# A change to a kernel

A Trainium2 kernel in raw Bass. Each change is traced through the code before it is run; then its result is given, and at the end why.

## The inputs

From the reference program:

~~~python
kernel_name = 'mk_seq_preln_d1_jaxref_r8_94be7d'
_drawn_inputs = setup_inputs
def setup_inputs(seed: int=0):
    np.random.seed(seed)
    _w = jnp.asarray
    def _L0_attn_setup():
        import jax, jax.numpy as jnp
        import numpy as np
        D_MODEL = 128
        NUM_HEADS = 16
        DEPTH = D_MODEL // NUM_HEADS
        def _split_heads(t, B, S):
            return t.reshape(B, S, NUM_HEADS, DEPTH).transpose(0, 2, 1, 3)
        key = jax.random.key(seed)
        ks = jax.random.split(key, 5)
        B, S = (2, 256)
        scale = 1.0 / np.sqrt(D_MODEL)
        return {'x': jax.random.normal(ks[0], (B, S, D_MODEL), dtype=jnp.float32), 'wq': jax.random.normal(ks[1], (D_MODEL, D_MODEL), dtype=jnp.float32) * scale, 'wk': jax.random.normal(ks[2], (D_MODEL, D_MODEL), dtype=jnp.float32) * scale, 'wv': jax.random.normal(ks[3], (D_MODEL, D_MODEL), dtype=jnp.float32) * scale, 'wo': jax.random.normal(ks[4], (D_MODEL, D_MODEL), dtype=jnp.float32) * scale, 'bo': jnp.zeros((D_MODEL,), dtype=jnp.float32)}
    _L0_attn_in = _L0_attn_setup()
    def _L0_ffn_setup():
        import jax, jax.numpy as jnp
        import numpy as np
        TOP_K = 2
        def _mlp(x, w_fc, w_proj):
            return jnp.square(jax.nn.relu(x @ w_fc.T)) @ w_proj.T
        key = jax.random.key(seed)
        ks = jax.random.split(key, 6)
        B, S, D, E = (4, 256, 128, 8)
        d_ff = 4 * D
        x = jax.random.normal(ks[0], (B, S, D), dtype=jnp.float32)
        router_w = jax.random.normal(ks[1], (E, D), dtype=jnp.float32) * 0.02
        w_fc = jax.random.normal(ks[2], (E, d_ff, D), dtype=jnp.float32) * 0.02
        w_proj = jax.random.normal(ks[3], (E, D, d_ff), dtype=jnp.float32) * 0.02
        shared_fc = jax.random.normal(ks[4], (d_ff, D), dtype=jnp.float32) * 0.02
        shared_proj = jax.random.normal(ks[5], (D, d_ff), dtype=jnp.float32) * 0.02
        return {'x': x, 'router_w': router_w, 'w_fc': w_fc, 'w_proj': w_proj, 'shared_fc': shared_fc, 'shared_proj': shared_proj}
    _L0_ffn_in = _L0_ffn_setup()
    _d = {'L0_attn_x': _L0_attn_in['x'], 'L0_attn_wq': _L0_attn_in['wq'], 'L0_attn_wk': _L0_attn_in['wk'], 'L0_attn_wv': _L0_attn_in['wv'], 'L0_attn_wo': _L0_attn_in['wo'], 'L0_attn_bo': _L0_attn_in['bo'], 'L0_ffn_router_w': _L0_ffn_in['router_w'], 'L0_ffn_w_fc': _L0_ffn_in['w_fc'], 'L0_ffn_w_proj': _L0_ffn_in['w_proj'], 'L0_ffn_shared_fc': _L0_ffn_in['shared_fc'], 'L0_ffn_shared_proj': _L0_ffn_in['shared_proj']}
    _x0 = _d['L0_attn_x']
    _d['L0_attn_x'] = jax.random.normal(jax.random.fold_in(jax.random.key(seed), 1), (32, 256, 128), dtype=_x0.dtype)
    del _x0
    return _d
def setup_inputs(seed=0):
    import zlib
    import numpy as np
    out = dict(_drawn_inputs(seed))
    spreads = {'L0_attn_bo': (0.0, 0.1)}
    factors = {'L0_ffn_router_w': 3.234, 'L0_ffn_w_fc': 3.116, 'L0_ffn_w_proj': 2.854}
    for name, (base, spread) in spreads.items():
        noise = np.random.default_rng([zlib.crc32(name.encode()), seed]).standard_normal(out[name].shape)
        drawn = base * np.exp(spread * noise) if base else spread * noise
        out[name] = jnp.asarray(drawn.astype(out[name].dtype))
    for name, factor in factors.items():
        out[name] = (out[name] * factor).astype(out[name].dtype)
    return out
~~~

## The kernel

This version passes the check below. Parts that the changes do not touch are left out, as marked.

~~~python
import concourse.bass as bass
from concourse import mybir
from contextlib import ExitStack
F32 = mybir.dt.float32
BF16 = mybir.dt.bfloat16
I32 = mybir.dt.int32
ALU = mybir.AluOpType
ACT = mybir.ActivationFunctionType
AX = mybir.AxisListType
P = 128
TILE = 512
EPS = 1e-5
U = 4
class Batch:
# ... lines 15 to 21 left out
    def on(self):
        return self.i is not None or 0 <= self.c < self.total
    def mod(self, m):
        return self.c % m
    def times(self, k, n=0):
        return k * self.c + n if self.i is None else self.i * (k * self.unroll) + (k * self.c + n)
    def turn(self, m, k, n=0):
        return k * (self.c // m) + n if self.i is None else self.i * (k * (self.unroll // m)) + (k * (self.c // m) + n)
def wait(eng, sem, value):
    if isinstance(value, int) and value <= 0:
        return
    eng.wait_ge(sem, value)
SHARED_USES = [("xnT", 2), ("v", 1), ("mT", -1), ("xn2T", -4), ("concT", -3), ("wo", -3)]
def shared_use(t, name):
    at = [n for n, _ in SHARED_USES].index(name)
    def before(step, upto):
        return sum(0 <= s + d < t.total for s in range(-U, step) for _, d in SHARED_USES) + sum(
            0 <= step + d < t.total for _, d in SHARED_USES[:upto])
    if t.i is None:
        return before(t.c, at)
# ... lines 42 to 49 stand in the diff
    G = H // 4
    VW = 32
    PARTS = 3
    KR = PARTS * PARTS * DH
    KS = 96
    KM = KS + PARTS
    SCALE = float(DH) ** -0.5
    NT = B * QB
    FIRST, LOOPED = -3, U
    TURNS = (B - 4 - U) // U
    LAST = B + 4
    STORED = 16 * (1 + PARTS)
    STACKED = 16 * (PARTS + 1)
    with ExitStack() as ctx:
        def sb(name, shape, dt=F32):
            return ctx.enter_context(nc.sbuf_tensor(name, shape, dt))
        def ps(name, shape):
            return ctx.enter_context(nc.psum_tensor(name, shape, F32))
        def sem(name):
            return ctx.enter_context(nc.semaphore(name))
        ident = sb("ident", [P, P])
        minus_half = sb("minus_half", [P, QB])
# ... lines 72 to 77 stand in the diff
        centred1 = sb("centred1", [P, QB, D])
        rstd1 = sb("rstd1", [P, QB])
        xn1 = sb("xn1", [P, 2, QB, D])
        xnT = sb("xnT", [D, 2, S])
        qk_parts = sb("qk_parts", [P, 2, PARTS, 2, S], BF16)
        qk_rest = sb("qk_rest", [P, 2, S])
        q_stack = sb("q_stack", [KM, U, H, S], BF16)
        k_stack = sb("k_stack", [KM, U, H, S], BF16)
# ... lines 86 to 92 left out
        mT = sb("mT", [PARTS * H, S], BF16)
        probs = sb("probs", [P, 8, QB, S])
        o_sb = sb("o_sb", [P, 2, G, S])
        rden = sb("rden", [P, H])
        conc = sb("conc", [P, QB, H, DH])
        concT = sb("concT", [D, S])
        x_res = sb("x_res", [P, 2, QB, D])
        xb = sb("xb", [P, QB, D])
        x1 = sb("x1", [P, 2, QB, D])
        stats2 = sb("stats2", [P, QB, 6])
        mv2 = sb("mv2", [P, 2, QB, 2])
# ... lines 104 to 114 stand in the diff
        ps_shared = ps("ps_shared", [P, 512])
        ps_shared_bf = ps_shared[:, :].bitcast(BF16)
        consts_loaded = sem("consts_loaded")
        consts_ready = sem("consts_ready")
        half_ready = sem("half_ready")
# ... lines 120 to 145 left out
        pv_done = sem("pv_done")
        o_ready = sem("o_ready")
# ... lines 148 to 156 left out
        no_rows_ready = sem("no_rows_ready")
        slots_filled = sem("slots_filled")
        stats2_done = sem("stats2_done")
        mv2_ready = sem("mv2_ready")
# ... lines 161 to 166 stand in the diff
        x_rows = x.rearrange("b s d -> (b s) d")
        out_rows = out
        def x_batch(row):
            rows = x_rows[bass.ds(row, S), :]
            return rows.rearrange("(q p) d -> p q d", p=P)
        def steps(eng, step):
            for c in range(FIRST, LOOPED):
                step(Batch(None, c, B))
            with eng.Fori(0, TURNS) as i:
                for c in range(LOOPED, LOOPED + U):
                    step(Batch(i, c, B))
            for c in range(LOOPED + U * TURNS, LAST + 1):
                step(Batch(None, c, B))
# ... lines 180 to 186 stand in the diff
            for n in range(U):
                for stack in (q_stack, k_stack):
                    sp.dma_start(stack[KR:KS, n, :, :].rearrange("p h t -> p (h t)"),
                                 filler[:, 0:1, :].broadcast_to([P, (KS - KR) * H * S // P // P, P])
                                 ).then_inc(rows_filled, 16)
                sp.dma_start(k_stack[KS:KM, n, :, :].rearrange("p h t -> p (h t)"),
                             filler[0:96, 1:2, :].broadcast_to([96, PARTS * H * S // P // 96, P])
                             ).then_inc(rows_filled, 16)
            def fill_slots(tile):
                sp.dma_start(slot_rows[bass.ds(tile, TILE), :].rearrange("(q p) d -> p q d", p=P),
                             no_rows[:, :, :]).then_inc(slots_filled, 16)
            sp.wait_ge(no_rows_ready, 2)
            sp.dma_start(out[B * S:B * S + TILE, :].rearrange("(q p) d -> p q d", p=P),
                         no_rows[:, :, 0:D]).then_inc(slots_filled, 16)
            for n in range(LAST + 1 - FIRST, TILES):
                fill_slots(n * TILE)
            def step(t):
# ... lines 204 to 206 left out
                if t.i is not None or t.c - FIRST < TILES:
# ... lines 208 to 219 left out
                if t.c == FIRST and t.i is None:
                    sp.dma_start(x_in[:, 0, :, :], x_batch(0)).then_inc(x_loaded[0], 16)
                if b.on:
                    wait(sp, xn1_ready, b.times(1, -1))
                    sp.dma_start(x_in[:, b.mod(2), :, :], x_batch(b.times(S))).then_inc(x_loaded[b.mod(2)], 16)
                b = t - 2
                if b.on:
                    wait(sp, xb_ready, b.times(1, -1))
                    sp.dma_start(x_res[:, b.mod(2), :, :], x_batch(b.times(S))).then_inc(xres_loaded[b.mod(2)], 16)
                b = t - 4
                if b.on:
                    wait(sp, stats2_done, b.times(1, 1))
                    sp.dma_start(out_rows[bass.ds(b.times(S), S), :].rearrange("(q p) d -> p q d", p=P),
                                 x1[:, b.mod(2), :, :]).then_inc(x1_stored[b.mod(2)], 16)
                b = t - 1
                if b.on:
                    wait(sp, shared_free, shared_after(t, "mT"))
# ... lines 237 to 247 left out
            sp.wait_ge(slots_filled, 16 * (1 + TILES))
            for n in range(2):
                sp.wait_ge(x1_stored[n], 16 * (B // 2))
        @block.gpsimd
        def _(pool):
            pool.memset(ident[:, :], 0.0).then_inc(consts_ready, 1)
            pool.wait_ge(consts_ready, 1)
            pool.affine_select(out=ident[:, :], in_=ident[:, :], compare_op=ALU.not_equal, fill=1.0, base=0,
                               pattern=[[-1, P]], channel_multiplier=1).then_inc(consts_ready, 1)
# ... lines 257 to 260 left out
            pool.memset(no_rows[:, :, :], 0.0).then_inc(no_rows_ready, 1)
            pool.wait_ge(no_rows_ready, 1)
            pool.iota(no_rows[:, :, D + 1].bitcast(I32), pattern=[[P, TILE // P]], base=B * S,
                      channel_multiplier=1).then_inc(no_rows_ready, 1)
# ... lines 265 to 271 stand in the diff
                                   mv[:, b.mod(2), :, 0:1].broadcast_to([P, QB, D]), ALU.subtract).then_inc(chain, 1)
                wait(pool, chain, b.times(3, 1))
                pool.tensor_tensor(rs[:, :], rs[:, :], minus_half[:, :], ALU.pow).then_inc(chain, 1)
                wait(pool, chain, b.times(3, 3))
                return pool.tensor_tensor(out_, centred[:, :, :], rs[:, :].unsqueeze(2).broadcast_to([P, QB, D]),
                                          ALU.mult)
            def step(t):
                b = t - 3
                if b.on:
                    wait(pool, xres_loaded[b.mod(2)], b.turn(2, 16, 16))
                    wait(pool, stats2_done, b.times(1))
                    for q in range(QB):
                        last = pool.tensor_tensor(xb[:, q, :], x_res[:, b.mod(2), q, :], bo_sb[:, :], ALU.add)
                    last.then_inc(xb_ready, 1)
# ... lines 286 to 301 left out
                    wait(pool, rows_kept, b.times(1))
                    normalise(mv2, centred2, rstd2, xn2[:, :, :], x1[:, b.mod(2), :, :],
                              rstd2_steps, b).then_inc(xn2_ready, 1)
            steps(pool, step)
# ... lines 306 to 312 stand in the diff
                b = t + 2
                wait(pe, shared_free, shared_use(t, "xnT"))
                wait(pe, xn1_ready, b.times(1, 1))
                for q in range(QB):
                    last = pe.transpose(ps_shared[:, q * P:(q + 1) * P], xn1[:, b.mod(2), q, :], ident[:, :])
                last.then_inc(xnT_done, 1)
            def project_qk(t):
                b = t + 2
                wait(pe, shared_free, shared_after(t, "xnT"))
                wait(pe, conc_ready, b.times(QB, -4 * QB))
                pe.matmul(ps_qk[:, 0, :], wq_sb[:, :], xnT[:, b.mod(2), :], start=True, stop=True)
                pe.matmul(ps_qk[:, 1, :], wk_sb[:, :], xnT[:, b.mod(2), :], start=True, stop=True,
                          skip_group_check=True).then_inc(qk_done, 1)
            def project_v(t):
                b = t + 1
                wait(pe, shared_free, shared_use(t, "v"))
                for q in range(QB):
                    last = pe.matmul(ps_shared[:, q * D:(q + 1) * D], xnT[:, b.mod(2), q * P:(q + 1) * P], wv_sb[:, :],
                                     start=True, stop=True, skip_group_check=True)
                last.then_inc(v_done, 1)
            def scores(b, h):
# ... lines 334 to 336 left out
                for q in range(QB):
                    last = pe.matmul(ps_s[S_BANK[h]][:, q, :], q_stack[0:KS, b.mod(U), h, q * P:(q + 1) * P],
                                     k_stack[0:KS, b.mod(U), h, :], start=True, stop=True, skip_group_check=True)
                last.then_inc(scores_done, 1)
            def maxT(t):
                b = t - 1
                wait(pe, shared_free, shared_use(t, "mT"))
                wait(pe, m_lo_ready, b.times(1, 1))
                for q in range(QB):
                    last = pe.transpose(ps_shared_bf[:, q * P:(q + 1) * P],
                                        m_parts[:, q, :, :].rearrange("p i h -> p (i h)"), ident_bf[:, :])
                last.then_inc(mT_done, 1)
            def scoresT(b, h):
# ... lines 350 to 352 left out
                for k in range(QB):
                    last = pe.matmul(ps_st[h % 2][:, k, :], k_stack[0:KM, b.mod(U), h, k * P:(k + 1) * P],
                                     q_stack[0:KM, b.mod(U), h, :], start=True, stop=True, skip_group_check=True)
                last.then_inc(scoresT_done, 1)
            def pv(b, g):
                wait(pe, exp_done, b.times(H, 4 * g + 4))
                wait(pe, o_ready, b.times(G, g))
                for k in range(QB):
                    for j in range(4):
                        h = 4 * g + j
                        last = pe.matmul(ps_o[32 * j:32 * j + VW, 0:S], v_aug[:, b.mod(U), k, h, :],
                                         probs[:, h % 8, k, :], start=k == 0, stop=k == QB - 1,
                                         skip_group_check=True)
                last.then_inc(pv_done, 1)
            def oT(b, q):
                wait(pe, o_ready, b.times(G, G))
                if q == 0:
                    wait(pe, qk_rest_ready, b.times(1, 5) if b.i is not None else min(b.c + 5, B))
                else:
                    wait(pe, conc_ready, b.times(QB, q))
                for g in range(G):
                    last = pe.transpose(ps_ot[:, g, :], o_sb[:, b.mod(2), g, q * P:(q + 1) * P], ident[:, :])
                last.then_inc(ot_done, 1)
            def xn2T_use(t):
                b = t - 4
                wait(pe, shared_free, shared_use(t, "xn2T"))
                wait(pe, xn2_ready, b.times(1, 1))
                for q in range(QB):
                    last = pe.transpose(ps_shared[:, q * P:(q + 1) * P], xn2[:, q, :], ident[:, :])
                last.then_inc(xn2T_done, 1)
            def concT_use(t):
                b = t - 3
                wait(pe, shared_free, shared_use(t, "concT"))
                wait(pe, conc_ready, b.times(QB, QB))
                for q in range(QB):
                    last = pe.transpose(ps_shared[:, q * P:(q + 1) * P],
                                        conc[:, q, :, :].rearrange("p h d -> p (h d)"), ident[:, :])
                last.then_inc(concT_done, 1)
            def project_o(t):
                wait(pe, shared_free, shared_after(t, "concT"))
                for q in range(QB):
# ... lines 394 to 399 stand in the diff
                    if h == 0 and l.on:
                        xnT_use(t)
                    if h == 3 and a.on:
                        project_v(t)
# ... lines 404 to 414 left out
                        scores(t, h)
                    if c.on:
                        scoresT(c, h)
                    if h == 1 and e.on:
# ... lines 419 to 424 stand in the diff
        @block.scalar
        def _(act):
            def xnT_copy(t):
                b = t + 2
                wait(act, xnT_done, b.times(1, 1))
                wait(act, v_done, b.times(1, -1))
                act.activation(xnT[:, b.mod(2), :], ps_shared[:, 0:S], ACT.Copy).then_inc(shared_free, 1)
            def q_hi(t):
# ... lines 433 to 435 left out
                act.activation(qk_parts[:, b.mod(2), 0, :, :], ps_qk[:, :, :], ACT.Copy).then_inc(qk_hi_ready, 1)
            def v_copy(t):
                b = t + 1
                wait(act, v_done, b.times(1, 1))
                wait(act, pv_done, b.times(G, -(U - 1) * G))
                act.activation(v_aug[:, b.mod(U), :, :, 0:DH],
                               ps_shared[:, 0:QB * D].rearrange("p (q h d) -> p q h d", q=QB, h=H),
                               ACT.Copy).then_inc(shared_free, 1)
            def exp(b, h):
                wait(act, scoresT_done, b.times(H, h + 1))
                if h % 4 == 0:
                    wait(act, pv_done, b.times(G, h // 4 - 1))
                act.activation(probs[:, h % 8, :, :], ps_st[h % 2][:, :, :], ACT.Exp,
                               scale=SCALE).then_inc(exp_done, 1)
            def o_copy(b, g):
                wait(act, pv_done, b.times(G, g + 1))
                if g == 0:
                    wait(act, ot_done, b.times(QB, -QB))
                act.activation(o_sb[:, b.mod(2), g, :], ps_o[:, 0:S], ACT.Copy).then_inc(o_ready, 1)
# ... lines 455 to 463 stand in the diff
                b = t - 3
                wait(act, concT_done, b.times(1, 1))
                act.activation(concT[:, :], ps_shared[:, 0:S], ACT.Copy).then_inc(shared_free, 1)
            def qk_mid(t):
                b = t + 2
                wait(act, qk_rest_ready, b.times(1, 1))
                act.activation(qk_parts[:, b.mod(2), 1, :, :], qk_rest[:, :, :], ACT.Copy).then_inc(qk_mid_ready, 1)
            def mT_copy(t):
# ... lines 472 to 474 left out
                act.activation(mT[:, :], ps_shared_bf[0:PARTS * H, 0:S], ACT.Copy).then_inc(shared_free, 1)
            def step(t):
                l, a, m, c, e, f = t + 2, t + 1, t - 1, t - 2, t - 3, t - 4
                for h in range(H):
                    if h == 0 and l.on:
                        xnT_copy(t)
                    if h == 3 and a.on:
                        v_copy(t)
                    if h == 2 and e.on:
                        o_copy(e, G - 1)
                    if h == 5 and m.on:
# ... lines 486 to 491 stand in the diff
                        concT_copy(t)
                    if c.on:
                        exp(c, h)
                    if h == 13 and l.on:
# ... lines 496 to 502 left out
        def _(dve):
# ... lines 504 to 507 left out
            def norm_stats(src, stats, stats_done, b):
                for q in range(QB):
                    last = dve.bn_stats(stats[:, q, :], src[:, b.mod(2), q, :])
                last.then_inc(stats_done, 1)
                wait(dve, stats_done, b.times(1, 1))
            def norm_mean_variance(stats, mv, mv_ready, b):
                for q in range(QB):
                    last = dve.bn_aggr(mv[:, b.mod(2), q, :], stats[:, q, :])
                last.then_inc(mv_ready, 1)
# ... lines 517 to 528 left out
            def row_max(b, h):
                wait(dve, scores_done, b.times(H, h + 1))
                dve.tensor_reduce(neg_max[:, b.mod(2), :, h], ps_s[S_BANK[h]][:, :, :], AX.X, ALU.max,
# ... lines 532 to 553 left out
            def normalise(b, q):
                wait(dve, rden_ready, b.times(QB, q + 1))
                wait(dve, concT_done, b.times(1))
                dve.tensor_tensor(conc[:, q, :, :], heads[:, :, 0:DH],
                                  rden[:, :].unsqueeze(2).broadcast_to([P, H, DH]),
                                  ALU.mult).then_inc(conc_ready, 1)
            def residual(t):
# ... lines 561 to 565 left out
                dve.tensor_tensor(x1[:, b.mod(2), :, :], ps_shared[:, 0:QB * D].rearrange("p (q d) -> p q d", q=QB),
                                  xb[:, :, :], ALU.add).then_inc(shared_free, 1)
            def stats_out(t):
                b = t - 3
                wait(dve, shared_free, shared_after(t, "wo"))
                wait(dve, mv2_ready, b.times(1))
                norm_stats(x1, stats2, stats2_done, b)
            def step(t):
# ... lines 574 to 588 left out
                        residual(t)
                    if h == 15 and e.on:
                        stats_out(t)
                    if t.on:
                        row_max(t, h)
# ... lines 594 to 602 stand in the diff
    Q = C // P
    CHUNKS = NT // Q
    TILES = table.shape[1]
    TOP_K = 2
    MOST = NT * P // C
    V2 = 2
    with ExitStack() as ctx:
        def sb(name, shape, dt=F32):
            return ctx.enter_context(nc.sbuf_tensor(name, shape, dt))
        def ps(name, shape):
# ... lines 613 to 628 stand in the diff
        choice_row = sb("choice_row", [P, TOP_K, NT], I32)
        before = sb("before", [P, NT, E])
        sums = [sb(f"sums{n}", [P, NT, E]) for n in range(2)]
        slot = sb("slot", [P, NT, E])
        limit_i = sb("limit_i", [P, 1, MOST], I32)
        limit = sb("limit", [P, 1, MOST])
        over = sb("over", [P, E, MOST])
        tiles = sb("tiles", [P, 1, E])
        tiles_sum = sb("tiles_sum", [P, 1, E])
        base = sb("base", [P, 1, E])
        tile_i = sb("tile_i", [P, TILES, 1], I32)
        tile_f = sb("tile_f", [P, TILES, 1])
        ended = sb("ended", [P, TILES, E])
        expert = sb("expert", [P, TILES])
        earlier = sb("earlier", [P, P], BF16)
        ones_bf = sb("ones_bf", [P, P], BF16)
        relu = sb("relu", [P, 2, C])
# ... lines 646 to 659 stand in the diff
        chosen_ready = sem("chosen_ready")
        counts_done = sem("counts_done")
        consts = sem("r_consts")
        ids_ready = sem("ids_ready")
# ... lines 664 to 673 left out
        block = ctx.enter_context(nc.Block())
# ... lines 675 to 677 left out
            with eng.Fori(0, CHUNKS // V2 - 1) as i:
                for c in range(V2, 2 * V2):
                    step(Batch(i, c, CHUNKS, V2))
        def chunk_rows(c):
# ... lines 682 to 688 stand in the diff
                wait(sp, ysum_ready, c.times(1, -1))
                sp.dma_start(x1c[:, c.mod(2), :, :], chunk_rows(c)).then_inc(x1_loaded[c.mod(2)], 16)
            def store(c):
                wait(sp, ysum_ready, c.times(1, 1))
# ... lines 693 to 703 left out
        @block.gpsimd
        def _(pool):
            pool.memset(earlier[:, :], 1.0).then_inc(consts, 1)
            pool.wait_ge(consts, 1)
# ... lines 708 to 713 stand in the diff
                      channel_multiplier=1).then_inc(ids_ready, 1)
            pool.wait_ge(ids_ready, 1)
            for r, (ready, sent) in enumerate(((first_ready, first_sent), (second_ready, second_sent))):
                pool.wait_ge(ready, 1)
                for t in range(NT):
                    pool.indirect_dma_start(out=slot_rows, out_offset=bass.IndirectOffsetOnAxis(
                        choice_row[:, r, t:t + 1], 0), in_=rows[:, t, :], in_offset=None).then_inc(sent, 16)
# ... lines 721 to 731 stand in the diff
                for q in range(Q):
                    for f in range(FC):
                        last = pe.matmul(ps_y[c.mod(2)][:, q, :], hid[:, c.mod(2), f, q * P:(q + 1) * P],
                                         proj_sb[:, f, :], start=f == 0, stop=f == FC - 1, skip_group_check=True)
                last.then_inc(y_done, 1)
            def step(c):
                for f in range(FC):
                    wait(pe, relu_done, c.times(FC, f - 1))
# ... lines 740 to 746 stand in the diff
                              stop=True).then_inc(counts_done, 1)
                if (c - 1).on:
                    down(c - 1)
            chunks(pe, step)
            down(Batch(None, CHUNKS - 1, CHUNKS, V2))
        @block.scalar
        def _(act):
            act.wait_ge(logits_shifted, 1)
            act.activation(prob[:, :, :], prob[:, :, :], ACT.Exp).then_inc(exp_done, 1)
# ... lines 756 to 769 left out
        def _(dve):
            count = [0]
            def link(ins):
                ins.then_inc(chain, 1)
                count[0] += 1
# ... lines 775 to 811 stand in the diff
                a, b = sums[now], sums[1 - now]
                dve.tensor_copy(b[:, 0:n, :], a[:, 0:n, :])
                link(dve.tensor_tensor(b[:, n:NT, :], a[:, n:NT, :], a[:, 0:NT - n, :], ALU.add))
                now, n = 1 - now, 2 * n
            up_to = sums[now]
            link(dve.tensor_copy(limit[:, :, :], limit_i[:, :, :]))
            link(dve.tensor_tensor(over[:, :, :], up_to[:, NT - 1, :].unsqueeze(2).broadcast_to([P, E, MOST]),
                                   limit[:, :, :].broadcast_to([P, E, MOST]), ALU.is_gt))
            link(dve.tensor_reduce(tiles[:, 0, :], over[:, :, :], AX.X, ALU.add))
            link(dve.tensor_copy(tiles_sum[:, :, :], tiles[:, :, :]))
            for e in range(1, E):
                link(dve.tensor_tensor(tiles_sum[:, :, e:e + 1], tiles_sum[:, :, e:e + 1], tiles_sum[:, :, e - 1:e],
                                       ALU.add))
            link(dve.tensor_tensor(base[:, :, :], tiles_sum[:, :, :], tiles[:, :, :], ALU.subtract))
            link(dve.tensor_scalar(base[:, :, :], base[:, :, :], float(C), None, ALU.mult))
            link(dve.tensor_tensor(slot[:, :, :], up_to[:, :, :], ps_count[:, :, :], ALU.subtract))
            link(dve.tensor_tensor(slot[:, :, :], slot[:, :, :], ps_before[:, :, :], ALU.add))
            link(dve.tensor_tensor(slot[:, :, :], slot[:, :, :], base[:, :, :].broadcast_to([P, NT, E]), ALU.add))
            for r in range(TOP_K):
                link(dve.tensor_tensor(above[:, :, :], choice[r][:, :, :], slot[:, :, :], ALU.mult))
                link(dve.tensor_reduce(choice_slot[:, r, :], above[:, :, :], AX.X, ALU.add))
            link(dve.tensor_copy(choice_row[:, :, :], choice_slot[:, :, :]))
            dve.tensor_copy(rows[:, :, D], choice_weight[:, 0, :]).then_inc(first_ready, 1)
            link(dve.tensor_copy(tile_f[:, :, :], tile_i[:, :, :]))
            link(dve.tensor_tensor(ended[:, :, :], tile_f[:, :, :].broadcast_to([P, TILES, E]),
                                   tiles_sum[:, :, :].broadcast_to([P, TILES, E]), ALU.is_ge))
            link(dve.tensor_reduce(expert[:, :], ended[:, :, :], AX.X, ALU.add))
            link(dve.tensor_scalar(expert[:, :], expert[:, :], float(E - 1), None, ALU.min))
            link(dve.tensor_copy(table[:, :], expert[:, :]))
            def step(c):
# ... lines 842 to 844 left out
                dve.tensor_tensor(ysum[:, c.mod(2), :, :], ps_y[c.mod(2)][:, :, :], x1c[:, c.mod(2), :, :],
                                  ALU.add).then_inc(ysum_ready, 1)
            chunks(dve, step)
            dve.wait_ge(first_sent, 16 * NT)
            dve.tensor_copy(rows[:, :, D], choice_weight[:, 1, :]).then_inc(second_ready, 1)
def experts(nc, w_fc, w_proj, slot_rows, table, out):
    E, D, F = w_fc.shape
    FC = F // P
    TILES = table.shape[1]
    C = slot_rows.shape[0] // TILES
    Q = C // P
    RW = slot_rows.shape[1]
    V = 3
    TURNS = (TILES - V) // V - 1
    assert TILES % V == 0
    with ExitStack() as ctx:
        def sb(name, shape, dt=F32):
            return ctx.enter_context(nc.sbuf_tensor(name, shape, dt))
        def ps(name, shape):
            return ctx.enter_context(nc.psum_tensor(name, shape, F32))
        def sem(name):
            return ctx.enter_context(nc.semaphore(name))
# ... lines 867 to 875 left out
        ps_xT = ps("ps_xT", [D, C])
        ps_h = [ps(f"ps_he{n}", [P, C]) for n in range(4)]
        ps_y = [ps(f"ps_ye{n}", [P, Q, D]) for n in range(V)]
# ... lines 879 to 891 left out
        block = ctx.enter_context(nc.Block())
        def steps(eng, step, last=TILES):
            for c in range(V):
                step(Batch(None, c, TILES, V))
            with eng.Fori(0, TURNS) as i:
                for c in range(V, 2 * V):
                    step(Batch(i, c, TILES, V))
            for c in range(V + TURNS * V, last + 1):
                step(Batch(None, c, TILES, V))
        @block.sync
        def _(sp):
            def load(b):
                n = b.mod(V)
                e = sp.value_load(table[0:1, bass.ds(b.times(1), 1)], min_val=0, max_val=E - 1)
                wait(sp, marks_ready, b.times(1, -(V - 1)))
                sp.dma_start(tile_rows[:, n, :, :],
                             slot_rows[bass.ds(b.times(C), C), :].rearrange("(q p) d -> p q d", p=P)
                             ).then_inc(rows_loaded[n], 16)
                wait(sp, y_done, b.times(1, -(V - 1)))
                sp.dma_start(fc[:, n, :], w_fc[bass.ds(e, 1), :, :].rearrange("a d f -> (a d) f")).then_inc(fc_loaded[n], 16)
                sp.dma_start(proj[:, n, :, :], w_proj[bass.ds(e, 1), :, :].rearrange("a (c p) d -> p (a c) d", p=P)
                             ).then_inc(proj_loaded[n], 16)
            for c in range(V):
                load(Batch(None, c, TILES, V))
            with sp.Fori(0, TILES // V - 1) as i:
                for c in range(V, 2 * V):
                    load(Batch(i, c, TILES, V))
        @block.gpsimd
        def _(pool):
            pool.memset(ident[:, :], 0.0).then_inc(ident_ready, 1)
            pool.wait_ge(ident_ready, 1)
            pool.affine_select(out=ident[:, :], in_=ident[:, :], compare_op=ALU.not_equal, fill=1.0, base=0,
                               pattern=[[-1, P]], channel_multiplier=1).then_inc(ident_ready, 1)
            def step(b):
# ... lines 926 to 929 left out
                for q in range(Q):
                    pool.indirect_dma_start(
                        out=out, out_offset=bass.IndirectOffsetOnAxis(marks[:, b.mod(V), q, 1:2].bitcast(I32), 0),
                        in_=y[:, b.mod(V), q, :], in_offset=None, compute_op=ALU.add).then_inc(added[b.mod(V)], 16)
            for c in range(TILES):
                step(Batch(None, c, TILES, V))
            for n in range(V):
                pool.wait_ge(added[n], 16 * Q * (TILES // V))
        @block.tensor
        def _(pe):
            pe.wait_ge(ident_ready, 2)
            def turn_rows(b):
                wait(pe, rows_loaded[b.mod(V)], b.turn(V, 16, 16))
                wait(pe, xT_ready, b.times(1))
                for q in range(Q):
                    last = pe.transpose(ps_xT[:, q * P:(q + 1) * P], tile_rows[:, b.mod(V), q, 0:D], ident[:, :])
                last.then_inc(xT_done, 1)
# ... lines 947 to 953 left out
            def down(b):
# ... lines 955 to 957 left out
                for q in range(Q):
                    for f in range(FC):
                        last = pe.matmul(ps_y[b.mod(V)][:, q, :], hid[:, b.mod(V), f, q * P:(q + 1) * P],
                                         proj[:, b.mod(V), f, :], start=f == 0, stop=f == FC - 1,
                                         skip_group_check=True)
                last.then_inc(y_done, 1)
            turn_rows(Batch(None, 0, TILES, V))
# ... lines 965 to 973 left out
        def _(act):
# ... lines 975 to 984 left out
        def _(dve):
# ... lines 986 to 993 left out
            def weigh(b):
                wait(dve, y_done, b.times(1, 1))
                wait(dve, marks_ready, b.times(1, 1))
                for q in range(Q):
                    last = dve.tensor_scalar(y[:, b.mod(V), q, :], ps_y[b.mod(V)][:, q, :],
                                             marks[:, b.mod(V), q, 0:1], None, ALU.mult)
                last.then_inc(y_ready, 1)
            rows_turned(Batch(None, 0, TILES, V))
# ... lines 1002 to 1014 left out
_INS = ["x", "wq", "wk", "wv", "wo", "bo", "router_w", "w_fc", "w_proj", "shared_fc", "shared_proj"]
def build(nc, x, wq, wk, wv, wo, bo, router_w, w_fc, w_proj, shared_fc, shared_proj, out):
    B, S, D = x.shape
    E = router_w.shape[1]
    C = out.shape[0] - B * S
    TILES = (2 * B * S - E) // C + E
# ... lines 1021 to 1030 stand in the diff
    import concourse.bacc as _bacc
    from concourse import mybir as _mybir
    from concourse.bass_utils import run_bass_kernel_spmd as _run
    a = {k: _np.asarray(v) for k, v in inputs.items()}
    d, heads = a["L0_attn_wq"].shape[0], 16
    def by_depth(w):
        return w.reshape(d, heads, -1).transpose(0, 2, 1).reshape(w.shape)
    laid = {
        "x": a["L0_attn_x"],
        "wq": by_depth(a["L0_attn_wq"]),
        "wk": by_depth(a["L0_attn_wk"]),
        "wv": a["L0_attn_wv"],
        "wo": a["L0_attn_wo"],
        "bo": a["L0_attn_bo"],
        "router_w": a["L0_ffn_router_w"].T,
        "w_fc": a["L0_ffn_w_fc"].transpose(0, 2, 1),
        "w_proj": a["L0_ffn_w_proj"].transpose(0, 2, 1),
        "shared_fc": a["L0_ffn_shared_fc"].T,
        "shared_proj": a["L0_ffn_shared_proj"].T,
# ... lines 1050 to 1052 left out
    for name in _INS:
        v = _np.ascontiguousarray(laid[name])
        arrays[f"in_{name}"] = v
        args.append(nc.dram_tensor(f"in_{name}", v.shape, _mybir.dt.from_np(v.dtype), kind="ExternalInput").ap())
    b, s, _ = a["L0_attn_x"].shape
# ... lines 1058 to 1061 left out
~~~

## The check

Each version is built for the chip and then run in the instruction-level simulator with its race detector on. The run must end, and the outputs must be finite and agree with the reference within bounds. A version can fail by a data race, a semaphore race, a deadlock, NaN or inf, wrong values, a read of memory that it has not written, or a refusal by the build. The simulator fills memory that was never written with NaN and refuses most reads of bytes that still belong to an earlier tile. The race detector takes semaphore waits and drains, with what follows from them, as order. Queue order serves between TensorE's matmuls and transposes, except in the row-tile case below; on another engine it does not order a compute instruction's write after an earlier compute instruction's read, whatever the distance. It also counts as data races, when nothing orders them, two engines on one PSUM bank and 32-partition quadrant, reads included; two matmuls from different row tiles of one tiling mode into one bank and quadrant; and two Pool instructions in which different Q7 cores both read or both write the same 16 partitions, the cores being counted from each operand's start partition. A wait on an engine's compute instruction covers its earlier compute instructions. Most reads of SBUF or PSUM bytes last written under another tensor's name are refused, padding included.

## Change 1, to the kernel above

~~~diff
--- before.py
+++ after.py
@@ -42,8 +42,9 @@
     return t.i * (U * len(SHARED_USES)) + (before(U, 0) + (t.c - U) * len(SHARED_USES) + at)
 def shared_after(t, name):
     return shared_use(t, name) + 1
-def attention(nc, x, wq, wk, wv, wo, bo, xn2T_all, rows, slot_rows, TILES, out):
+def attention(nc, x, wq, wk, wv, wo, bo, router_w, xn2T_all, rows, logits, slot_rows, TILES, out):
     B, S, D = x.shape
+    E = router_w.shape[1]
     H = 16
     DH = D // H
     QB = S // P
@@ -72,6 +73,7 @@
         eps_sb = sb("eps_sb", [P, QB])
         wq_sb, wk_sb, wv_sb, wo_sb = (sb(n, [D, D]) for n in ("wq_sb", "wk_sb", "wv_sb", "wo_sb"))
         bo_sb = sb("bo_sb", [P, D])
+        router_sb = sb("router_sb", [D, E])
         x_in = sb("x_in", [P, 2, QB, D])
         stats1 = sb("stats1", [P, QB, 6])
         mv1 = sb("mv1", [P, 2, QB, 2])
@@ -104,11 +106,13 @@
         centred2 = sb("centred2", [P, QB, D])
         rstd2 = sb("rstd2", [P, QB])
         xn2 = sb("xn2", [P, QB, D])
+        xn2T = sb("xn2T", [D, S])
         q_dram = nc.dram_tensor("q_parts", (2, PARTS, DH, H, S), BF16, kind="Internal").ap()
         k_dram = nc.dram_tensor("k_parts", (2, PARTS, PARTS, DH, H, S), BF16, kind="Internal").ap()
         ps_s = [ps(f"ps_s{n}", [P, QB, S]) for n in range(3)]
         ps_st = [ps(f"ps_st{n}", [P, QB, S]) for n in range(2)]
         ps_o = ps("ps_o", [P, 512])
+        ps_logits = ps_o[:, S:S + QB * E].rearrange("p (q e) -> p q e", q=QB)
         ps_turn = ps("ps_turn", [P, 512])
         ps_ot = ps_turn[:, :].rearrange("p (g t) -> p g t", g=G)
         ps_qk = ps_turn[:, :].rearrange("p (i t) -> p i t", i=2)
@@ -161,6 +165,9 @@
         rstd2_steps = sem("rstd2_steps")
         xn2_ready = sem("xn2_ready")
         xn2T_done = sem("xn2T_done")
+        xn2T_kept = sem("xn2T_kept")
+        logits_done = sem("logits_done")
+        logits_kept = sem("logits_kept")
         shared_free = sem("shared_free")
         S_BANK = [h % 3 for h in range(H - 1)] + [1]
         S_AGO = [next(n for n in range(1, H) if S_BANK[h - n] == S_BANK[h]) for h in range(H)]
@@ -180,7 +187,7 @@
         block = ctx.enter_context(nc.Block())
         @block.sync
         def _(sp):
-            for w, src in ((wq_sb, wq), (wk_sb, wk), (wv_sb, wv), (wo_sb, wo)):
+            for w, src in ((wq_sb, wq), (wk_sb, wk), (wv_sb, wv), (wo_sb, wo), (router_sb, router_w)):
                 sp.dma_start(w[:, :], src).then_inc(consts_loaded, 16)
             sp.dma_start(bo_sb[:, :], bo.rearrange("(a n) -> a n", a=1).broadcast_to([P, D])).then_inc(consts_loaded, 16)
             sp.wait_ge(consts_ready, 5)
@@ -265,7 +272,7 @@
             pool.memset(minus_half[:, :], -0.5).then_inc(half_ready, 1)
             pool.memset(eps_sb[:, :], EPS).then_inc(half_ready, 1)
             pool.wait_ge(half_ready, 2)
-            pool.wait_ge(consts_loaded, 16 * 5)
+            pool.wait_ge(consts_loaded, 16 * 6)
             def normalise(mv, centred, rs, out_, src, chain, b):
                 pool.tensor_tensor(rs[:, :], mv[:, b.mod(2), :, 1], eps_sb[:, :], ALU.add).then_inc(chain, 1)
                 pool.tensor_tensor(centred[:, :, :], src,
@@ -306,7 +313,7 @@
         @block.tensor
         def _(pe):
             pe.wait_ge(consts_ready, 5)
-            pe.wait_ge(consts_loaded, 16 * 5)
+            pe.wait_ge(consts_loaded, 16 * 6)
             pe.wait_ge(vpad_ready, 2)
             pe.wait_ge(rows_filled, 16 * 3 * U)
             def xnT_use(t):
@@ -394,6 +401,16 @@
                     last = pe.matmul(ps_shared[:, q * D:(q + 1) * D], concT[:, q * P:(q + 1) * P], wo_sb[:, :],
                                      start=True, stop=True, skip_group_check=True)
                 last.then_inc(wo_done, 1)
+            def route(t):
+                b = t - 4
+                wait(pe, shared_free, shared_after(t, "xn2T"))
+                wait(pe, logits_kept, b.times(1))
+                if t.i is None:
+                    wait(pe, o_ready, G * min(t.c - 1, B))
+                for q in range(QB):
+                    last = pe.matmul(ps_logits[:, q, :], xn2T[:, q * P:(q + 1) * P], router_sb[:, :],
+                                     start=True, stop=True, skip_group_check=True)
+                last.then_inc(logits_done, 1)
             def step(t):
                 l, a, m, c, e, f = t + 2, t + 1, t - 1, t - 2, t - 3, t - 4
                 for h in range(H):
@@ -419,6 +436,8 @@
                         pv(e, G - 1)
                     if h in (5, 9, 13) and c.on:
                         pv(c, h // 4 - 1)
+                    if h == 13 and f.on:
+                        route(t)
                     if h in (4, 8) and e.on:
                         oT(e, h // 8)
             steps(pe, step)
@@ -455,9 +474,17 @@
             def xn2T_copy(t):
                 b = t - 4
                 wait(act, xn2T_done, b.times(1, 1))
-                act.activation(xn2T_all[:, bass.ds(b.times(S), S)], ps_shared[:, 0:S], ACT.Copy).then_inc(shared_free, 1)
+                wait(act, logits_done, b.times(1))
+                wait(act, xn2T_kept, b.times(1))
+                act.activation(xn2T[:, :], ps_shared[:, 0:S], ACT.Copy).then_inc(shared_free, 1)
+            def logits_copy(t):
+                b = t - 4
+                wait(act, logits_done, b.times(1, 1))
+                act.activation(logits[:, bass.ds(b.times(QB), QB), :], ps_logits, ACT.Copy).then_inc(logits_kept, 1)
             def rows_copy(t):
                 b = t - 4
+                wait(act, shared_free, shared_after(t, "xn2T"))
+                act.activation(xn2T_all[:, bass.ds(b.times(S), S)], xn2T[:, :], ACT.Copy).then_inc(xn2T_kept, 1)
                 wait(act, xn2_ready, b.times(1, 1))
                 act.activation(rows[:, bass.ds(b.times(QB), QB), 0:D], xn2[:, :, :], ACT.Copy).then_inc(rows_kept, 1)
             def concT_copy(t):
@@ -486,6 +513,8 @@
                         mT_copy(t)
                     if h in (6, 10, 14) and c.on:
                         o_copy(c, h // 4 - 1)
+                    if h == 14 and f.on:
+                        logits_copy(t)
                     if h == 8 and f.on:
                         xn2T_copy(t)
                     if h == 12 and e.on:
@@ -594,9 +623,9 @@
                 if e.on:
                     norm_mean_variance(stats2, mv2, mv2_ready, e)
             steps(dve, step)
-def route_and_share(nc, router_w, shared_fc, shared_proj, xn2T_all, rows, slot_rows, table, out):
-    D, NT = xn2T_all.shape[0], rows.shape[1]
-    E = router_w.shape[1]
+def route_and_share(nc, logits, shared_fc, shared_proj, xn2T_all, rows, slot_rows, table, out):
+    D = xn2T_all.shape[0]
+    _, NT, E = logits.shape
     F = shared_fc.shape[1]
     FC = F // P
     C = 512
@@ -613,16 +642,15 @@
             return ctx.enter_context(nc.psum_tensor(name, shape, F32))
         def sem(name):
             return ctx.enter_context(nc.semaphore(name))
-        rw_sb = sb("rw_sb", [D, E])
         fc_sb = sb("fc_sb", [D, F])
         proj_sb = sb("proj_sb", [P, FC, D])
         prob = sb("prob", [P, NT, E])
-        chosen = sb("chosen", [P, NT, E])
         chosen_bf = sb("chosen_bf", [P, NT, E], BF16)
         one_number = sb("one_number", [P, NT, 1])
+        top_prob = sb("top_prob", [P, TOP_K, NT])
         above = sb("above", [P, NT, E])
-        rank = sb("rank", [P, NT, E])
-        weight = sb("weight", [P, NT, E])
+        first_come_i = sb("first_come_i", [P, 1, E], I32)
+        first_come = sb("first_come", [P, 1, E])
         choice = [sb(f"choice{r}", [P, NT, E]) for r in range(TOP_K)]
         choice_weight = sb("choice_weight", [P, TOP_K, NT])
         choice_slot = sb("choice_slot", [P, TOP_K, NT])
@@ -646,14 +674,12 @@
         hid = sb("hid", [P, 2, FC, C])
         x1c = sb("x1c", [P, 2, Q, D])
         ysum = sb("ysum", [P, 2, Q, D])
-        ps_r = ps("ps_r", [P, NT, E])
         ps_before = ps("ps_before", [P, NT, E])
         ps_count = ps("ps_count", [P, NT, E])
         ps_h = [ps(f"ps_h{n}", [P, C]) for n in range(3)]
         ps_y = [ps(f"ps_y{n}", [P, Q, D]) for n in range(2)]
         w_loaded = sem("w_loaded")
         x1_loaded = [sem(f"x1_loaded{n}") for n in range(2)]
-        logits_done = sem("logits_done")
         logits_shifted = sem("logits_shifted")
         exp_done = sem("r_exp_done")
         chain = sem("r_chain")
@@ -682,7 +708,6 @@
             return out[bass.ds(c.times(C), C), :].rearrange("(q p) d -> p q d", p=P)
         @block.sync
         def _(sp):
-            sp.dma_start(rw_sb[:, :], router_w).then_inc(w_loaded, 16)
             sp.dma_start(fc_sb[:, :], shared_fc).then_inc(w_loaded, 16)
             sp.dma_start(proj_sb[:, :, :], shared_proj.rearrange("(c p) d -> p c d", p=P)).then_inc(w_loaded, 16)
             def load(c):
@@ -708,6 +733,7 @@
             pool.affine_select(out=earlier[:, :], in_=earlier[:, :], compare_op=ALU.is_gt, fill=0.0, base=0,
                                pattern=[[1, P]], channel_multiplier=-1).then_inc(consts, 1)
             pool.memset(ones_bf[:, :], 1.0).then_inc(consts, 1)
+            pool.iota(first_come_i[:, 0, :], pattern=[[-1, E]], base=E, channel_multiplier=0).then_inc(consts, 1)
             pool.iota(limit_i[:, 0, :], pattern=[[C, MOST]], base=0, channel_multiplier=0).then_inc(consts, 1)
             pool.iota(tile_i[:, :, 0], pattern=[[1, TILES]], base=0, channel_multiplier=0).then_inc(consts, 1)
             pool.iota(rows[:, :, D + 1].bitcast(I32), pattern=[[P, NT]], base=0,
@@ -721,11 +747,7 @@
             pool.wait_ge(second_sent, 16 * NT)
         @block.tensor
         def _(pe):
-            pe.wait_ge(w_loaded, 48)
-            for t in range(NT):
-                last = pe.matmul(ps_r[:, t, :], xn2T_all[:, t * P:(t + 1) * P], rw_sb[:, :], start=True, stop=True,
-                                 skip_group_check=True)
-            last.then_inc(logits_done, 1)
+            pe.wait_ge(w_loaded, 32)
             def down(c):
                 wait(pe, hid_done, c.times(FC, FC))
                 wait(pe, ysum_ready, c.times(1, -1))
@@ -740,7 +762,7 @@
                     pe.matmul(ps_h[f % 2][:, :], fc_sb[:, f * P:(f + 1) * P],
                               xn2T_all[:, bass.ds(c.times(C), C)], start=True, stop=True).then_inc(h_done, 1)
                 if c.i is None and c.c == 1:
-                    pe.wait_ge(consts, 3)
+                    pe.wait_ge(consts, 6)
                     pe.wait_ge(chosen_ready, 1)
                     pe.matmul(ps_before[:, :, :], earlier[:, :], chosen_bf[:, :, :], start=True, stop=True)
                     pe.matmul(ps_count[:, :, :], ones_bf[:, :], chosen_bf[:, :, :], start=True,
@@ -775,37 +797,35 @@
                 dve.wait_ge(chain, count[0])
             def each(a, n=E):
                 return a.broadcast_to([P, NT, n])
-            dve.wait_ge(logits_done, 1)
-            link(dve.tensor_reduce(one_number[:, :, 0], ps_r[:, :, :], AX.X, ALU.max))
-            dve.tensor_tensor(prob[:, :, :], ps_r[:, :, :], each(one_number[:, :, :]),
+            link(dve.tensor_reduce(one_number[:, :, 0], logits[:, :, :], AX.X, ALU.max))
+            dve.tensor_tensor(prob[:, :, :], logits[:, :, :], each(one_number[:, :, :]),
                               ALU.subtract).then_inc(logits_shifted, 1)
+            dve.wait_ge(consts, 6)
+            link(dve.tensor_copy(first_come[:, :, :], first_come_i[:, :, :]))
             dve.wait_ge(exp_done, 1)
             link(dve.tensor_reduce(one_number[:, :, 0], prob[:, :, :], AX.X, ALU.add))
             link(dve.reciprocal(one_number[:, :, 0], one_number[:, :, 0]))
             link(dve.tensor_tensor(prob[:, :, :], prob[:, :, :], each(one_number[:, :, :]), ALU.mult))
-            link(dve.memset(rank[:, :, :], 0.0))
-            for e in range(E):
-                one = prob[:, :, e:e + 1]
-                if e > 0:
-                    dve.tensor_tensor(above[:, :, 0:e], each(one, e), prob[:, :, 0:e], ALU.is_gt)
-                if e < E - 1:
-                    dve.tensor_tensor(above[:, :, e + 1:E], each(one, E - 1 - e), prob[:, :, e + 1:E], ALU.is_ge)
-                link(dve.memset(above[:, :, e:e + 1], 0.0))
-                link(dve.tensor_tensor(rank[:, :, :], rank[:, :, :], above[:, :, :], ALU.add))
-            dve.tensor_scalar(chosen_bf[:, :, :], rank[:, :, :], float(TOP_K), None, ALU.is_lt).then_inc(chosen_ready, 1)
-            link(dve.tensor_scalar(chosen[:, :, :], rank[:, :, :], float(TOP_K), None, ALU.is_lt))
             for r in range(TOP_K):
-                link(dve.tensor_scalar(choice[r][:, :, :], rank[:, :, :], float(r), None, ALU.is_equal))
-            link(dve.tensor_tensor(weight[:, :, :], prob[:, :, :], chosen[:, :, :], ALU.mult))
-            link(dve.tensor_reduce(one_number[:, :, 0], weight[:, :, :], AX.X, ALU.add))
+                link(dve.tensor_reduce(top_prob[:, r, :], prob[:, :, :], AX.X, ALU.max))
+                link(dve.tensor_tensor(above[:, :, :], prob[:, :, :],
+                                       top_prob[:, r, :].unsqueeze(2).broadcast_to([P, NT, E]), ALU.is_equal))
+                link(dve.tensor_tensor(above[:, :, :], above[:, :, :], first_come[:, :, :].broadcast_to([P, NT, E]),
+                                       ALU.mult))
+                link(dve.tensor_reduce(one_number[:, :, 0], above[:, :, :], AX.X, ALU.max))
+                link(dve.tensor_tensor(choice[r][:, :, :], each(one_number[:, :, :]),
+                                       first_come[:, :, :].broadcast_to([P, NT, E]), ALU.is_equal))
+                if r == 0:
+                    link(dve.scalar_tensor_tensor(prob[:, :, :], choice[0][:, :, :], -2.0, prob[:, :, :],
+                                                  ALU.mult, ALU.add))
+            dve.tensor_tensor(chosen_bf[:, :, :], choice[0][:, :, :], choice[1][:, :, :],
+                              ALU.add).then_inc(chosen_ready, 1)
+            link(dve.tensor_tensor(one_number[:, :, 0], top_prob[:, 0, :], top_prob[:, 1, :], ALU.add))
             link(dve.tensor_scalar(one_number[:, :, 0], one_number[:, :, 0], 1e-9, None, ALU.max))
             link(dve.reciprocal(one_number[:, :, 0], one_number[:, :, 0]))
-            link(dve.tensor_tensor(weight[:, :, :], weight[:, :, :], each(one_number[:, :, :]), ALU.mult))
             for r in range(TOP_K):
-                link(dve.tensor_tensor(above[:, :, :], choice[r][:, :, :], weight[:, :, :], ALU.mult))
-                link(dve.tensor_reduce(choice_weight[:, r, :], above[:, :, :], AX.X, ALU.add))
+                link(dve.tensor_tensor(choice_weight[:, r, :], top_prob[:, r, :], one_number[:, :, 0], ALU.mult))
             dve.wait_ge(counts_done, 1)
-            dve.wait_ge(consts, 5)
             link(dve.tensor_copy(sums[0][:, :, :], ps_count[:, :, :]))
             now, n = 0, 1
             while n < NT:
@@ -1021,10 +1041,11 @@
     with ExitStack() as ctx:
         xn2T_all = ctx.enter_context(nc.sbuf_tensor("xn2T_all", [D, B * S], F32))
         rows = ctx.enter_context(nc.sbuf_tensor("rows", [P, B * S // P, D + 2], F32))
+        logits = ctx.enter_context(nc.sbuf_tensor("logits", [P, B * S // P, E], F32))
         table = ctx.enter_context(nc.sbuf_tensor("table", [P, TILES], I32))
         slot_rows = nc.dram_tensor("slot_rows", (TILES * C, D + 2), F32, kind="Internal").ap()
-        attention(nc, x, wq, wk, wv, wo, bo, xn2T_all, rows, slot_rows, TILES, out)
-        route_and_share(nc, router_w, shared_fc, shared_proj, xn2T_all, rows, slot_rows, table, out)
+        attention(nc, x, wq, wk, wv, wo, bo, router_w, xn2T_all, rows, logits, slot_rows, TILES, out)
+        route_and_share(nc, logits, shared_fc, shared_proj, xn2T_all, rows, slot_rows, table, out)
         experts(nc, w_fc, w_proj, slot_rows, table, out)
 def kernel(**inputs):
     import numpy as _np
~~~

### Trace

1. The hunks in order.
 - `attention` takes `router_w` and `logits`.
 - SBUF gains `router_sb` [128, 8], `xn2T` [128, 256] and `logits` [P, 64, 8].
 - `ps_logits` is columns 256 to 271 of `ps_o`.
 - Three semaphores are new: `xn2T_kept`, `logits_done`, `logits_kept`.
 - A sixth constant DMA is added, and the waits become 16 * 6.
 - PE gains `route(t)` at h == 13. ACT gains `logits_copy` at h == 14. `xn2T_copy` now writes `xn2T`, and `rows_copy` copies it on.
 - The second phase loses its router weights, `ps_r` and its logits matmuls. It gains `first_come` and `top_prob`, and it replaces the rank loop by two max passes.
 - `consts` waits become 6, and `w_loaded` becomes 32.
 - `build` allocates `logits` and passes it on.

2. Constants. Four weights, `router_sb` and `bo_sb` make six DMAs, so 96 = 16 * 6 is the full count. `router_w` arrives as [128, 8], which matches `router_sb`. In the second phase `consts` gets memset, affine_select, memset and three counted iotas before `ids_ready`. The printed increments are 1 (`earlier`), 1 (select), 1 (`ones_bf`), 1 (`first_come_i`), then `limit_i` and `tile_i`, which makes 6. Both waits for 6 ask for the total. `w_loaded` has two DMAs, 32. These close.

3. Top-two arithmetic. `first_come` is 8, 7, ..., 1. An equality mask times this, then a max, picks the lowest index among ties. `choice[0]` times -2.0 added to `prob` puts the winner at or below -1, so the second max is another expert. The weights are the two maxima over their sum. `chosen_bf` is the sum of two disjoint masks. Each dependent op is linked through `chain`. The two ops that do not use `link` increment `logits_shifted` and `chosen_ready`, and their readers on ACT and PE wait for those. Is `one_number` rewritten while the subtract still reads it? `exp_done` follows `logits_shifted`, and DVE waits for it before the next reduce. It closes.

4. `xn2T`. The writer is ACT, from `ps_shared`. PE's `route` waits for `shared_after(t, "xn2T")`, the count after that copy. The next copy waits for `logits_done` at `b.times(1)`, so the preceding route has finished reading. It also waits for `xn2T_kept` at `b.times(1)`, so the copy into `xn2T_all` has finished. Where `rows_copy` is called is left out. The order between the buffer's accesses closes on the printed waits.

5. PSUM placement. `ps_o` is [P, 512] fp32, exactly 2 KiB, one bank. `pv` writes columns 0 to 255 over quadrants 0 to 3. `ps_logits` occupies bytes 1024 to 1087 of that same bank on all 128 partitions. The columns are disjoint. A `start=True` clears the bits over the bank, which matters here only for an open group. `pv(c, 2)` has closed its groups before `route`, and matmuls complete in order. The accumulation is not spoiled.

6. Does ACT read that bank while PE's `route` writes it? PE at h == 13 issues:
 - `pv(c, h // 4 - 1)`, that is `pv(c, 2)`, whose last matmul increments `pv_done`;
 - then `route(t)`.

 ACT at h == 14 issues `o_copy(c, 2)`: `wait(act, pv_done, b.times(G, g + 1))`, then a read of `ps_o[:, 0:S]`. Only after it comes `logits_copy`. Take t = 4, the first trip with f on: c is batch 2, f is batch 0. `o_copy(2, 2)` waits for `pv_done` >= 4 * 2 + 3 = 11, which `pv(2, 2)` supplies before `route` begins. `route` waits for the `xn2T` copy (ACT h == 8), for `logits_kept` >= 0, and, in the Fori body, for nothing on `o_ready`, since `if t.i is None:` is false when the body is built.

7. Could another wait order the pair? For ACT first, a PE wait for `o_ready` >= 4 * 2 + 3 = 11 before `route` would serve. The last such wait, in `pv(2, 2)`, is for `b.times(G, g)` = 10. For PE first, an ACT wait for `logits_done` before `o_copy` would serve; that wait stands in `logits_copy`, behind it. `exp(c, 13)` waits for `scoresT_done`, incremented before `pv(c, 2)`, and the shared-bank copy at h == 12 concerns an earlier use as well. The call at ACT h == 13 under `l.on` is left out. The one printed helper for l not yet placed there, `qk_mid`, waits on DVE work from a projection that feeds it, not on `route`. No printed line orders the two. The Trainium skill's PSUM page says a TensorE write and a ScalarE read in one bank and quadrant collide even at disjoint columns. The check counts it as a data race, in every looped step from t = 4.

8. The tail's extra wait. TURNS = (32 - 4 - 4) // 4 = 6, so the loop covers t = 4 to 27 and the tail begins at t = 28. There `route` waits for `o_ready` >= 4 * min(27, 32) = 108. Batches 0 to 25 give 104, and batch 26 groups 0 to 2 give 107. The 108th is `o_copy(26, 3)`, which waits for `pv_done` 108. That comes from `pv(e, G - 1)` on PE at h == 1 of t = 29, behind the blocked `route`. So PE waits on its own later instruction. This is a certain hang, but it lies 24 steps after the first collision.

9. Space. SBUF grows by about 3 KiB: 1 KiB for `xn2T`, 32 bytes for `router_sb`, 2 KiB for `logits`. Several attention buffers stand in left-out lines, so the total cannot be formed. PSUM grows by nothing in attention and shrinks in the second phase. An ACT Copy from PSUM into fp32 SBUF is legal, and `ps_logits` and its target are both [P, 2, 8].

10. Ranking. The bank race between `route` and `o_copy(c, 2)` follows from missing semaphore order, and it is met at t = 4. The hang on `o_ready` is met only at t = 28. A detector active during simulation should report the race first. If races were reported only after a finished run, the hang would show instead. The forecast is a data race on the `ps_o` bank.

Verdict before the run: it fails with a data race (chance of passing: 3 in 100).

### Result

The version failed with a data race.

~~~text
PsumBankConflict: PSUM bank conflict (core 0): Activation READ(ps_o) and the earlier PE WRITE(ps_o) both use PSUM bank 5, partitions 0-31, and nothing orders them: the earlier instruction is PE instruction #410 and engine Activation is only synchronized with PE instructions through #408.
Prior Instruction I-1552 :  PE Matmult out=[dt.float32@ps_o_set+264:[[512, 128], [1, 8]]] in=[dt.float32@router_sb_set:[[8, 128], [1, 8]], dt.float32@xn2T_set+128:[[256, 128], [1, 128]]] start_tensor_calc=True stop_tensor_calc=True tile_size=(128, 128) tile_position=(0, 0)  update:S[logits_done]++1
Current Instruction I-3626 : ACT Activation wait:S[pv_done]>=R[Activation_tmp_3623] out=[dt.float32@o_sb_set+512:[[2048, 128], [1, 256]]] in=[dt.float32@ps_o_set:[[512, 128], [1, 256]], 0, 1, 0] func=ActivationFunctionType.Copy  update:S[o_ready]++1
~~~

## Trying a fix

Steps 6 and 7 found this race: Activation's `o_copy` read of `ps_o` meets PE #410, a `route` matmul, in bank 5, while Activation is synchronized only through #408. Step 8's overlarge tail count is cured too. `route` must follow `o_copy(c, 1)` and precede the awaited `pv(c, 2)`.

~~~diff
--- before.py
+++ after.py
@@ -406,6 +406,5 @@
                 wait(pe, shared_free, shared_after(t, "xn2T"))
                 wait(pe, logits_kept, b.times(1))
-                if t.i is None:
-                    wait(pe, o_ready, G * min(t.c - 1, B))
+                wait(pe, o_ready, (t - 2).times(G, 2) if t.i is not None else min(G * (t.c - 2) + 2, G * B))
                 for q in range(QB):
                     last = pe.matmul(ps_logits[:, q, :], xn2T[:, q * P:(q + 1) * P], router_sb[:, :],
@@ -435,8 +434,8 @@
                     if h == 1 and e.on:
                         pv(e, G - 1)
+                    if h == 13 and f.on:
+                        route(t)
                     if h in (5, 9, 13) and c.on:
                         pv(c, h // 4 - 1)
-                    if h == 13 and f.on:
-                        route(t)
                     if h in (4, 8) and e.on:
                         oT(e, h // 8)
~~~

`o_copy(c, 2)` waits for `pv_done`, which now covers `route`. The `o_ready` count is the one `pv(c, 2)` needs anyway; at t = 34 it is 128, already awaited by `oT`. `logits_copy` stays behind `o_copy(c, 2)`, and the next `pv` waits for a later `exp`. Clearing written-bits leaves the logits' data. The remaining risk is a hidden fault around the left-out `rows_copy` call or in the second phase; a pass is likely. Chance of passing: 88 in 100.

The patched version passed the check.

The pass bears out that the patch cures the race. It was not run on a chip. The corrected tail count was never tested alone. All of the change is kept, but `pv(c, 2)` and `o_copy(c, 2)` now stand behind `route` and its waits. The try says that `route` must precede `pv(c, 2)`, but that is only one way to order the pair. `route` could also stay behind `pv(c, 2)` with a wait for `o_copy(c, 2)` itself; whether that is free of deadlock rests on left-out lines, and it was not run.

## Why change 1 failed

The deciding rule stands in the check and on the Trainium skill's PSUM page: two engines may not touch one bank and quadrant at once, even in disjoint columns. That page measured an error and wrong reads for a TensorE write with a ScalarE read, so a chip is exposed whenever the two overlap. Before the change PE wrote nothing to `ps_o` between `pv(c, 2)` and its copy.

The trace in hindsight. The forecast was right. Steps 6 and 7 decided it.

One statement in step 7 is false: `qk_mid` is not the only printed ACT helper for l that the printed step lines leave unplaced. `q_hi`, which copies out the `ps_qk` that `project_qk` fills, is another, and the trace did not weigh it. The forecast does not change. Step 7 also leaves open where ACT's `l.on` call at h == 13 leads; the message closes that for this pair. Step 4 leaves open where `rows_copy` is called.

Step 8's second fault was not run but recounts: at t = 28 `route` wants 4 * 27 = 108, 107 is reachable, and the 108th needs `pv(26, 3)` at t = 29. In the patched version the count at t = 28 is 4 * 26 + 2 = 106, which `o_copy(26, 1)` supplies, and from t = 34 it is 128. The failing run also settles that the detector reports the race before that later hang.

To carry over. When a small matmul result moves into spare columns of a PSUM bank in use, list every other engine's access to that bank in the quadrants written, around the new write, and find for each an order that follows from the waits or drains, in the looped steps as well as the unrolled ones. Check any count-based wait at the first tail step against the increments still queued behind it.
